# Expert phase: the down projection's second half computed from split float32r operands, with the extra remainder formed on GpSimd and the weight splitting re-cut into four pieces

A Trainium2 kernel in raw Bass, reviewed for correctness before it was run.

## The reference

~~~python
import numpy as np
import jax
import jax.numpy as jnp
def _softmax(x, axis=-1):
    return jax.nn.softmax(x, axis=axis)
def _gelu(x):
    return jax.nn.gelu(x, approximate=True)
def _silu(x):
    return jax.nn.silu(x)
def _sigmoid(x):
    return jax.nn.sigmoid(x)
def _layernorm(x, axis=-1, eps=1e-05):
    m = jnp.mean(x, axis=axis, keepdims=True)
    v = jnp.var(x, axis=axis, keepdims=True)
    return (x - m) / jnp.sqrt(v + eps)
def _scatter_add(tgt, idx, src, axis=0):
    return tgt.at[idx].add(src)
def _segment_sum(src, seg, n):
    return jax.ops.segment_sum(src, seg, n)
kernel_name = 'mk_hybrid_d1_jaxref_r8_981449'
def setup_inputs(seed: int=0):
    np.random.seed(seed)
    _w = jnp.asarray
    def _L0_attn_a_setup():
        import jax, jax.numpy as jnp
        import numpy as np
        D_MODEL = 128
        N_HEAD = 16
        HEAD_SIZE = D_MODEL // N_HEAD
        LAYER_ID = 12
        N_LAYER = 24
        HEAD_SIZE_DIVISOR = 8
        TM_DIM = 32
        TD_DIM = 64
        B, T = (4, 128)
        EPS = 1e-05 * HEAD_SIZE_DIVISOR ** 2
        def _wkv6(r, k, v, w, u):
            Bc, Tc, H, K = r.shape
            wdec = jnp.exp(-jnp.exp(w))
            def step(S, inp):
                r_t, k_t, v_t, wd_t = inp
                kv = k_t[:, :, :, None] * v_t[:, :, None, :]
                y = jnp.einsum('bhk,bhkj->bhj', r_t, S + u[None, :, :, None] * kv)
                S = S * wd_t[:, :, :, None] + kv
                return (S, y)
            S0 = jnp.zeros((Bc, H, K, K), r.dtype)
            xs = (jnp.swapaxes(r, 0, 1), jnp.swapaxes(k, 0, 1), jnp.swapaxes(v, 0, 1), jnp.swapaxes(wdec, 0, 1))
            _, ys = jax.lax.scan(step, S0, xs)
            return jnp.swapaxes(ys, 0, 1).reshape(Bc, Tc, H * K)
        key = jax.random.key(seed)
        ks = jax.random.split(key, 12)
        C = D_MODEL
        r0 = LAYER_ID / (N_LAYER - 1)
        r1 = 1.0 - LAYER_ID / N_LAYER
        ddd = np.arange(C, dtype=np.float64) / C
        time_maa_x = (1.0 - ddd ** r1).astype(np.float32)
        time_maa_w = (1.0 - ddd ** r1).astype(np.float32)
        time_maa_k = (1.0 - ddd ** r1).astype(np.float32)
        time_maa_v = (1.0 - (ddd ** r1 + 0.3 * r0)).astype(np.float32)
        time_maa_r = (1.0 - ddd ** (0.5 * r1)).astype(np.float32)
        time_maa_g = (1.0 - ddd ** (0.5 * r1)).astype(np.float32)
        n = np.arange(C, dtype=np.float64)
        time_decay = (-6.0 + 5.0 * (n / (C - 1)) ** (0.7 + 1.3 * r0)).astype(np.float32)
        zig = ((n + 1) % 3 - 1) * 0.1
        time_faaaa = (r0 * (1 - n / (C - 1)) + zig).astype(np.float32).reshape(N_HEAD, HEAD_SIZE)
        s = 1.0 / np.sqrt(C)
        inp = {'x': jax.random.normal(ks[0], (B, T, C), jnp.float32), 'time_maa_x': jnp.asarray(time_maa_x), 'time_maa_w': jnp.asarray(time_maa_w), 'time_maa_k': jnp.asarray(time_maa_k), 'time_maa_v': jnp.asarray(time_maa_v), 'time_maa_r': jnp.asarray(time_maa_r), 'time_maa_g': jnp.asarray(time_maa_g), 'time_maa_w1': jax.random.uniform(ks[1], (C, TM_DIM * 5), jnp.float32, -0.01, 0.01), 'time_maa_w2': jax.random.uniform(ks[2], (5, TM_DIM, C), jnp.float32, -0.01, 0.01), 'time_decay': jnp.asarray(time_decay), 'time_decay_w1': jax.random.uniform(ks[3], (C, TD_DIM), jnp.float32, -0.01, 0.01), 'time_decay_w2': jax.random.uniform(ks[4], (TD_DIM, C), jnp.float32, -0.01, 0.01), 'time_faaaa': jnp.asarray(time_faaaa), 'W_r': jax.random.normal(ks[5], (C, C), jnp.float32) * s, 'W_k': jax.random.normal(ks[6], (C, C), jnp.float32) * s, 'W_v': jax.random.normal(ks[7], (C, C), jnp.float32) * s, 'W_g': jax.random.normal(ks[8], (C, C), jnp.float32) * s, 'W_o': jax.random.normal(ks[9], (C, C), jnp.float32) * s, 'ln_gamma': jnp.ones((C,), jnp.float32), 'ln_beta': jnp.zeros((C,), jnp.float32)}
        return inp
    _L0_attn_a_in = _L0_attn_a_setup()
    def _L0_attn_b_setup():
        import math
        import jax, jax.numpy as jnp
        import numpy as np
        B, S, D, H = (2, 256, 128, 16)
        HD = D // H
        LAMBDA_MAX = 0.5
        AMP_EPS = 1e-06
        def _amp_norm(t):
            a = jax.nn.softplus(t)
            return a / jnp.sqrt(jnp.mean(a * a, axis=-1, keepdims=True) + AMP_EPS)
        key = jax.random.key(seed)
        ks = jax.random.split(key, 8)
        x = jax.random.normal(ks[0], (B, S, D), jnp.float32)
        w = lambda k, std: std * jax.random.normal(k, (D, D), jnp.float32)
        return {'x': x, 'Wq': w(ks[1], 0.02), 'Wk': w(ks[2], 0.02), 'Wv': w(ks[3], 0.02), 'Wo': w(ks[4], 0.02), 'Wqp': w(ks[5], 0.005), 'Wkp': w(ks[6], 0.005), 'lambda_raw': jnp.full((H,), float(np.arctanh(0.5)), jnp.float32)}
    _L0_attn_b_in = _L0_attn_b_setup()
    def _L0_ffn_setup():
        import jax, jax.numpy as jnp
        import numpy as np
        B, S, H, E, K = (4, 256, 128, 8, 2)
        key = jax.random.key(seed)
        k0, k1, k2, k3 = jax.random.split(key, 4)
        x = jax.random.normal(k0, (B, S, H), dtype=jnp.float32)
        router_w = jax.random.normal(k1, (E, H), dtype=jnp.float32) * np.float32(1.0 / np.sqrt(H))
        xav1 = np.float32(np.sqrt(2.0 / (2 * H + H)))
        w1 = jax.random.normal(k2, (E, 2 * H, H), dtype=jnp.float32) * xav1
        w2 = jax.random.normal(k3, (E, H, 2 * H), dtype=jnp.float32) * xav1
        return {'x': x, 'router_w': router_w, 'w1': w1, 'w2': w2}
    _L0_ffn_in = _L0_ffn_setup()
    _d = {'L0_attn_a_x': _L0_attn_a_in['x'], 'L0_attn_a_time_maa_x': _L0_attn_a_in['time_maa_x'], 'L0_attn_a_time_maa_w': _L0_attn_a_in['time_maa_w'], 'L0_attn_a_time_maa_k': _L0_attn_a_in['time_maa_k'], 'L0_attn_a_time_maa_v': _L0_attn_a_in['time_maa_v'], 'L0_attn_a_time_maa_r': _L0_attn_a_in['time_maa_r'], 'L0_attn_a_time_maa_g': _L0_attn_a_in['time_maa_g'], 'L0_attn_a_time_maa_w1': _L0_attn_a_in['time_maa_w1'], 'L0_attn_a_time_maa_w2': _L0_attn_a_in['time_maa_w2'], 'L0_attn_a_time_decay': _L0_attn_a_in['time_decay'], 'L0_attn_a_time_decay_w1': _L0_attn_a_in['time_decay_w1'], 'L0_attn_a_time_decay_w2': _L0_attn_a_in['time_decay_w2'], 'L0_attn_a_time_faaaa': _L0_attn_a_in['time_faaaa'], 'L0_attn_a_W_r': _L0_attn_a_in['W_r'], 'L0_attn_a_W_k': _L0_attn_a_in['W_k'], 'L0_attn_a_W_v': _L0_attn_a_in['W_v'], 'L0_attn_a_W_g': _L0_attn_a_in['W_g'], 'L0_attn_a_W_o': _L0_attn_a_in['W_o'], 'L0_attn_a_ln_gamma': _L0_attn_a_in['ln_gamma'], 'L0_attn_a_ln_beta': _L0_attn_a_in['ln_beta'], 'L0_attn_b_Wq': _L0_attn_b_in['Wq'], 'L0_attn_b_Wk': _L0_attn_b_in['Wk'], 'L0_attn_b_Wv': _L0_attn_b_in['Wv'], 'L0_attn_b_Wo': _L0_attn_b_in['Wo'], 'L0_attn_b_Wqp': _L0_attn_b_in['Wqp'], 'L0_attn_b_Wkp': _L0_attn_b_in['Wkp'], 'L0_attn_b_lambda_raw': _L0_attn_b_in['lambda_raw'], 'L0_ffn_router_w': _L0_ffn_in['router_w'], 'L0_ffn_w1': _L0_ffn_in['w1'], 'L0_ffn_w2': _L0_ffn_in['w2']}
    _x0 = _d['L0_attn_a_x']
    _d['L0_attn_a_x'] = jax.random.normal(jax.random.fold_in(jax.random.key(seed), 1), (8, 512, 128), dtype=_x0.dtype)
    del _x0
    return _d
def reference(L0_attn_a_x, L0_attn_a_time_maa_x, L0_attn_a_time_maa_w, L0_attn_a_time_maa_k, L0_attn_a_time_maa_v, L0_attn_a_time_maa_r, L0_attn_a_time_maa_g, L0_attn_a_time_maa_w1, L0_attn_a_time_maa_w2, L0_attn_a_time_decay, L0_attn_a_time_decay_w1, L0_attn_a_time_decay_w2, L0_attn_a_time_faaaa, L0_attn_a_W_r, L0_attn_a_W_k, L0_attn_a_W_v, L0_attn_a_W_g, L0_attn_a_W_o, L0_attn_a_ln_gamma, L0_attn_a_ln_beta, L0_attn_b_Wq, L0_attn_b_Wk, L0_attn_b_Wv, L0_attn_b_Wo, L0_attn_b_Wqp, L0_attn_b_Wkp, L0_attn_b_lambda_raw, L0_ffn_router_w, L0_ffn_w1, L0_ffn_w2):
    def _L0_attn_a_ref(x, time_maa_x, time_maa_w, time_maa_k, time_maa_v, time_maa_r, time_maa_g, time_maa_w1, time_maa_w2, time_decay, time_decay_w1, time_decay_w2, time_faaaa, W_r, W_k, W_v, W_g, W_o, ln_gamma, ln_beta):
        import jax, jax.numpy as jnp
        import numpy as np
        D_MODEL = 128
        N_HEAD = 16
        HEAD_SIZE = D_MODEL // N_HEAD
        LAYER_ID = 12
        N_LAYER = 24
        HEAD_SIZE_DIVISOR = 8
        TM_DIM = 32
        TD_DIM = 64
        B, T = (4, 128)
        EPS = 1e-05 * HEAD_SIZE_DIVISOR ** 2
        def _wkv6(r, k, v, w, u):
            Bc, Tc, H, K = r.shape
            wdec = jnp.exp(-jnp.exp(w))
            def step(S, inp):
                r_t, k_t, v_t, wd_t = inp
                kv = k_t[:, :, :, None] * v_t[:, :, None, :]
                y = jnp.einsum('bhk,bhkj->bhj', r_t, S + u[None, :, :, None] * kv)
                S = S * wd_t[:, :, :, None] + kv
                return (S, y)
            S0 = jnp.zeros((Bc, H, K, K), r.dtype)
            xs = (jnp.swapaxes(r, 0, 1), jnp.swapaxes(k, 0, 1), jnp.swapaxes(v, 0, 1), jnp.swapaxes(wdec, 0, 1))
            _, ys = jax.lax.scan(step, S0, xs)
            return jnp.swapaxes(ys, 0, 1).reshape(Bc, Tc, H * K)
        Bc, Tc, C = x.shape
        H, K = (N_HEAD, HEAD_SIZE)
        xs = jnp.pad(x, ((0, 0), (1, 0), (0, 0)))[:, :-1]
        xx = xs - x
        xxx = x + xx * time_maa_x
        m = jnp.tanh(xxx @ time_maa_w1).reshape(Bc, Tc, 5, TM_DIM)
        m = jnp.einsum('btfe,fec->fbtc', m, time_maa_w2)
        mw, mk, mv, mr, mg = (m[0], m[1], m[2], m[3], m[4])
        xw = x + xx * (time_maa_w + mw)
        xk = x + xx * (time_maa_k + mk)
        xv = x + xx * (time_maa_v + mv)
        xr = x + xx * (time_maa_r + mr)
        xg = x + xx * (time_maa_g + mg)
        r = xr @ W_r
        k = xk @ W_k
        v = xv @ W_v
        g = jax.nn.silu(xg @ W_g)
        w = time_decay + jnp.tanh(xw @ time_decay_w1) @ time_decay_w2
        y = _wkv6(r.reshape(Bc, Tc, H, K), k.reshape(Bc, Tc, H, K), v.reshape(Bc, Tc, H, K), w.reshape(Bc, Tc, H, K), time_faaaa)
        yg = y.reshape(Bc, Tc, H, K)
        mu = jnp.mean(yg, axis=-1, keepdims=True)
        var = jnp.mean((yg - mu) ** 2, axis=-1, keepdims=True)
        yn = ((yg - mu) / jnp.sqrt(var + EPS)).reshape(Bc, Tc, C)
        yn = yn * ln_gamma + ln_beta
        return yn * g @ W_o
    def _L0_attn_b_ref(x, Wq, Wk, Wv, Wo, Wqp, Wkp, lambda_raw):
        import math
        import jax, jax.numpy as jnp
        import numpy as np
        B, S, D, H = (2, 256, 128, 16)
        HD = D // H
        LAMBDA_MAX = 0.5
        AMP_EPS = 1e-06
        def _amp_norm(t):
            a = jax.nn.softplus(t)
            return a / jnp.sqrt(jnp.mean(a * a, axis=-1, keepdims=True) + AMP_EPS)
        b, s, d = x.shape
        split = lambda t: t.reshape(b, s, H, HD)
        q = split(x @ Wq)
        k = split(x @ Wk)
        v = split(x @ Wv)
        scale = 1.0 / math.sqrt(HD)
        scores_dot = jnp.einsum('bihd,bjhd->bhij', q, k) * scale
        q_amp = _amp_norm(q)
        k_amp = _amp_norm(k)
        q_phi = math.pi * jnp.tanh(split(x @ Wqp))
        k_phi = math.pi * jnp.tanh(split(x @ Wkp))
        q_cos = q_amp * jnp.cos(q_phi)
        q_sin = q_amp * jnp.sin(q_phi)
        k_cos = k_amp * jnp.cos(k_phi)
        k_sin = k_amp * jnp.sin(k_phi)
        scores_phase = (jnp.einsum('bihd,bjhd->bhij', q_cos, k_cos) + jnp.einsum('bihd,bjhd->bhij', q_sin, k_sin)) * scale
        lam = (LAMBDA_MAX * jnp.tanh(lambda_raw))[None, :, None, None]
        scores = scores_dot + lam * scores_phase
        causal = jnp.tril(jnp.ones((s, s), bool))
        scores = jnp.where(causal[None, None], scores, -jnp.inf)
        attn = jax.nn.softmax(scores, axis=-1)
        out = jnp.einsum('bhij,bjhd->bihd', attn, v).reshape(b, s, d)
        return out @ Wo
    def _L0_ffn_ref(x, router_w, w1, w2):
        import jax, jax.numpy as jnp
        import numpy as np
        B, S, H, E, K = (4, 256, 128, 8, 2)
        bsz, seq, hidden = x.shape
        n_experts = w1.shape[0]
        tokens = x.reshape(-1, hidden)
        T = tokens.shape[0]
        logits = tokens @ router_w.T
        topv, topi = jax.lax.top_k(logits, K)
        w = jax.nn.softmax(topv, axis=-1).astype(tokens.dtype)
        gate = jnp.zeros((T, n_experts), tokens.dtype).at[jnp.arange(T)[:, None], topi].add(w)
        out = jnp.zeros_like(tokens)
        for e in range(n_experts):
            h = jax.nn.gelu(tokens @ w1[e].T, approximate=False)
            y = h @ w2[e].T
            out = out + gate[:, e:e + 1] * y
        return out.reshape(bsz, seq, hidden)
    x = L0_attn_a_x
    x = x + _L0_attn_a_ref(_layernorm(x, axis=-1), L0_attn_a_time_maa_x, L0_attn_a_time_maa_w, L0_attn_a_time_maa_k, L0_attn_a_time_maa_v, L0_attn_a_time_maa_r, L0_attn_a_time_maa_g, L0_attn_a_time_maa_w1, L0_attn_a_time_maa_w2, L0_attn_a_time_decay, L0_attn_a_time_decay_w1, L0_attn_a_time_decay_w2, L0_attn_a_time_faaaa, L0_attn_a_W_r, L0_attn_a_W_k, L0_attn_a_W_v, L0_attn_a_W_g, L0_attn_a_W_o, L0_attn_a_ln_gamma, L0_attn_a_ln_beta)
    x = x + _L0_ffn_ref(_layernorm(x, axis=-1), L0_ffn_router_w, L0_ffn_w1, L0_ffn_w2)
    x = x + _L0_attn_b_ref(_layernorm(x, axis=-1), L0_attn_b_Wq, L0_attn_b_Wk, L0_attn_b_Wv, L0_attn_b_Wo, L0_attn_b_Wqp, L0_attn_b_Wkp, L0_attn_b_lambda_raw)
    x = x + _L0_ffn_ref(_layernorm(x, axis=-1), L0_ffn_router_w, L0_ffn_w1, L0_ffn_w2)
    return x
_drawn_inputs = setup_inputs
def setup_inputs(seed=0):
    import zlib
    import numpy as np
    out = dict(_drawn_inputs(seed))
    spreads = {'L0_attn_a_ln_gamma': (1.0, 0.2),
     'L0_attn_a_ln_beta': (0.0, 0.1),
     'L0_attn_b_lambda_raw': (0.5493061542510986, 0.6)}
    factors = {'L0_attn_a_time_maa_x': 5.281,
     'L0_attn_a_time_maa_w': 8.0,
     'L0_attn_a_time_maa_w1': 3.332,
     'L0_attn_a_time_maa_w2': 2.963,
     'L0_attn_a_time_decay_w1': 8.0,
     'L0_attn_a_time_decay_w2': 8.0,
     'L0_attn_b_Wq': 8.0,
     'L0_attn_b_Wk': 8.0,
     'L0_attn_b_Wv': 3.003,
     'L0_attn_b_Wo': 3.333,
     'L0_attn_b_Wqp': 8.0,
     'L0_attn_b_Wkp': 8.0}
    for name, (base, spread) in spreads.items():
        noise = np.random.default_rng([zlib.crc32(name.encode()), seed]).standard_normal(out[name].shape)
        drawn = base * np.exp(spread * noise) if base else spread * noise
        out[name] = jnp.asarray(drawn.astype(out[name].dtype))
    for name, factor in factors.items():
        out[name] = (out[name] * factor).astype(out[name].dtype)
    return out
~~~

## The kernel before

This version passed the check below.

Parts that the change does not touch are left out, as marked.

~~~python
from contextlib import ExitStack
import numpy as np
import concourse.bass as bass
from concourse import mybir
ALU = mybir.AluOpType
ACT = mybir.ActivationFunctionType
F32 = mybir.dt.float32
F32R = mybir.dt.float32r
BF16 = mybir.dt.bfloat16
AX_X = mybir.AxisListType.X
P = 128
NB = 8
T = 512
TC = T // P
NT = NB * TC
C = 128
H = 16
HD = C // H
NE = 8
PI = float(np.nextafter(np.float32(np.pi), np.float32(0)))
LAMBDA_MAX = 0.5
AMP_EPS = 1e-6
MIX_TERMS = (0, 1, 2, 3, 4)
HC = 2
LN_EPS = 1e-5
GN_EPS = 1e-5 * 8 ** 2
LOWEST = -3e38
EXPERT_SHAPES = dict(router=[P, NE], w1=[P, NE * HC * P], w2=[P, NE * HC * C])
def constants():
# ... lines 30 to 41 left out
    return {
        "selections": sel,
        "ident": np.eye(P, dtype=np.float32),
        "codes": np.tile(np.arange(NE, 0, -1, dtype=np.float32), (P, TC)),
    }
def layout(inputs):
# ... lines 48 to 60 left out
    out = {
# ... lines 62 to 72 left out
        "lambda_raw": np.tile(t["lambda_raw"], HD)[:, None],
# ... lines 74 to 78 left out
class Loaded:
    def __init__(self, nc, ctx, name, **shapes):
        self.landed = ctx.enter_context(nc.semaphore(f"{name}_landed"))
        self.full = 16 * len(shapes)
        self.tiles = [ctx.enter_context(nc.sbuf_tensor(f"{name}_{n}", shape, F32)) for n, shape in shapes.items()]
    def load(self, sp, *sources):
        for tile, source in zip(self.tiles, sources):
            sp.dma_start(tile[:, 0:source.shape[1]], source).then_inc(self.landed, 16)
    def wait(self, engine):
        engine.wait_ge(self.landed, self.full)
class Rows:
    def __init__(self, nc, ctx):
        def sb(name, shape):
            return ctx.enter_context(nc.sbuf_tensor(name, shape, F32))
        self.x, self.ident = sb("x_rows", [P, NT * C]), sb("identity", [P, P])
        self.minus_half, self.codes = sb("minus_half", [P, TC]), sb("expert_codes", [P, TC * NE])
        self.loaded = ctx.enter_context(nc.semaphore("loaded"))
        self.rest_loaded = ctx.enter_context(nc.semaphore("rest_loaded"))
        self.started = ctx.enter_context(nc.semaphore("started"))
def load(nc, aps, rows, mixing, experts, attention):
    EARLY = 2 * T
# ... lines 100 to 176 left out
def rwkv_phase(nc, x, ident, minus_half, rest_loaded, started, loads):
    J = HD
    HALF = P // 2
    ORDER = [0, 2, 4, 6, 1, 3, 5, 7]
    PROD, BY_ACT, BY_DVE = 8, 6, 2
    BONUS, SCALED, GATED, STEPS = 1, 2, 3, 3
    SUMS = 3
    with ExitStack() as ctx:
        def sb(name, shape, dt=F32):
            return ctx.enter_context(nc.sbuf_tensor(f"rwkv_{name}", shape, dt))
        def ps(name, shape=(P, T), dt=F32):
            return ctx.enter_context(nc.psum_tensor(f"rwkv_{name}", list(shape), dt))
        def sem(name):
            return ctx.enter_context(nc.semaphore(f"rwkv_{name}"))
        W_LORA1, W_LORA2, W_DECAY1, W_DECAY2 = 0, 160, 800, 864
        W_K, W_V, W_R, W_G, W_O = 992, 1120, 1248, 1376, 1504
        w, col, sel, spread_f32 = loads.tiles
        MAA_X, MAA, DECAY, U, GAMMA, BETA = 0, 1, 6, 7, 8, 9
        SUM_HEAD, MEAN_HEAD, CENTRE = 64, 64 + P, 64 + 2 * P
# ... lines 196 to 261 left out
        def _(pe):
# ... lines 263 to 338 left out
            def centre(b):
                pe.wait_ge(y_copied, b + 1)
                mm(ps_y[:], sel[:, CENTRE:CENTRE + P], y[:], start=True, stop=True).then_inc(s_done, 1)
            def variance(b):
                pe.wait_ge(square_ready, b + 1)
# ... lines 344 to 396 left out
        def _(act):
# ... lines 398 to 433 left out
            def tail(b, slot):
                if slot == 1:
                    wait(sum_done, b * SUMS + 3)
                    fn(y[:], ps_y[:], ACT.Copy).then_inc(y_copied, 1)
                if slot == 2:
                    wait(s_done, b * 4 + 2)
                    fn(square[:], ps_y[:], ACT.Square).then_inc(square_ready, 1)
                if slot == 5:
                    wait(y_order, b * STEPS + SCALED)
# ... lines 443 to 511 left out
        def _(v):
# ... lines 513 to 519 left out
            def front(b, s, slot, first=False):
                p = lambda n: ps_p[n % 2]
                if slot == 0:
                    v.wait_ge(xT_ready, b + 1)
                    tt(xx[:], xT[:, 0:T], ps_t[:], ALU.subtract).then_inc(xx_ready, 1)
                    v.wait_ge(xx_ready, b * 2 + 1)
                    stt(xxx[:], xx[:], col[:, MAA_X:MAA_X + 1], xT[:, 1:T + 1], ALU.mult, ALU.add).then_inc(xx_ready, 1)
# ... lines 527 to 533 left out
                if slot == 6:
                    v.wait_ge(v_rounded, b + 1)
                    tt(v_low[:, s, :], p(5)[:], v_high[:, s, :].bitcast(F32), ALU.subtract).then_inc(dve_free, 1)
                if slot == 7:
                    v.wait_ge(tanh_g_ready, b + 1)
                    stt(gate[:, s, :], tanh_g[:], 1.0, p(7)[:], ALU.add, ALU.mult).then_inc(dve_free, 1)
            def tail(b, s, slot):
# ... lines 541 to 543 left out
                if slot == 5:
                    v.wait_ge(inv_ready, b + 1)
                    tt(z[:], ps_y[:], inv_std[:], ALU.mult).then_inc(y_order, 1)
                if slot == 6:
                    v.wait_ge(z_shifted, b + 1)
# ... lines 549 to 595 left out
def attention_stage(nc, x, ident, minus_half, started, loads):
    UH, FR, ROWS = H // 2, 24, 96
    PIECES, TILES = 20, 22
    SLOTS = range(PIECES)
    SCALE = HD ** -0.5
    PLACE = {0: (0, 4 * P), 1: (4 * P, 3 * P), 3: (7 * P, P), 2: (8 * P, 2 * P)}
    PT = 10 * P
    LAST = NB - 1
    FULL = 7 * T
    STACK, KEPT = 4 * 16, 2 * 16
    FIRST = [0, 3, 4, 1, 5, 6, 7, 2]
    TURN_OF = {b: n for n, b in enumerate(FIRST)}
# ... lines 608 to 619 left out
    TURN = {use: n for n, use in enumerate(order)}
    MAXIMA = []
# ... lines 622 to 627 left out
    with ExitStack() as ctx:
        def sb(name, shape, dt=F32):
            return ctx.enter_context(nc.sbuf_tensor(f"attn_{name}", shape, dt))
        def ps(name, shape, dt=F32):
            return ctx.enter_context(nc.psum_tensor(f"attn_{name}", list(shape), dt))
        def sem(name):
            return ctx.enter_context(nc.semaphore(f"attn_{name}"))
        w, mean_head, mask_f32, col = loads.tiles
        W_Q, W_K, W_QP, W_KP, W_V, W_O = (n * P for n in range(6))
        LAMBDA, ONE, EPS, QUARTER = (slice(n, n + 1) for n in (0, 2, 3, 4))
        scratch = [nc.dram_tensor(f"attn_kept{b}", (2, 6, HD, H, T), F32, kind="Internal").ap() for b in range(NB)]
        value_kept = [nc.dram_tensor(f"attn_values{b}", (P, FULL), F32, kind="Internal").ap() for b in range(NB)]
        norm = Norm(nc, sb, sem, x, minus_half, started)
        with ExitStack() as before_stacks:
            early = [before_stacks.enter_context(nc.sbuf_tensor(f"attn_early{s}", [P, UH, T], F32)) for s in range(2)]
# ... lines 643 to 668 left out
        LAMBDA_READY, COLUMNS_READY, CAST = 1, 2, 3
# ... lines 670 to 678 left out
        SIZE, EXP, LOG, SQUARE, INVERSE, SOFT_STEPS = 1, 2, 3, 4, 5, 5
        AMP_STEPS = 3
# ... lines 681 to 701 left out
        def _(sp):
# ... lines 703 to 706 left out
            def fetch(b, part):
                if part == 0:
                    sp.wait_ge(stored[b], 16)
                    for s in range(2):
                        sp.wait_ge(low_ready[s], 3 * (b - 1))
                    sp.wait_ge(v_ready, b - 1)
                at = slice(0, 3 * T) if part == 0 else slice(3 * T, FULL)
                sp.dma_start(value[b % 2][:].rearrange("p n t -> p (n t)")[:, at],
                             value_kept[b][:, at]).then_inc(loaded[b % 2], 16)
            def keep(b, s, part):
                if part == 0:
                    sp.wait_ge(high_ready[s], 3 * b + 3)
                else:
                    sp.wait_ge(low_ready[s], 3 * b + 3)
                at = slice(3 * part, 3 * part + 3)
                sp.dma_start(scratch[b][s].rearrange("n d h t -> (d h) n t")[:, at, :],
# ... lines 723 to 733 left out
            def refill(b, q, half):
                if (q, half) == (0, 0):
                    for s in range(2):
                        sp.wait_ge(kept[s], KEPT * (b + 2))
                sp.wait_ge(h_done, (b * 2 + q) * PIECES + 10 * half + 10)
                stack_heads(b + 1, q, half)
            for s in range(2):
# ... lines 741 to 783 left out
        def _(pe):
# ... lines 785 to 820 left out
            def scores_for_maximum(u, m):
# ... lines 822 to 825 left out
                def tiles(m):
                    t, _, heads = MAXIMA[m]
                    return ps_g[(u * TILES + m) % 3][:, 0:heads * (t + 1) * P].rearrange("p (h k) -> p h k", h=heads)
                def free(m):
                    if u * TILES + m >= 3:
                        pe.wait_ge(g_free, u * TILES + m - 2)
                def score(m, i, **flags):
                    t, h, _ = MAXIMA[m]
                    return mm(tiles(m)[:, i, :], stack[0][q][0:ROWS, h + i, t * P:(t + 1) * P],
                              stack[1][q][0:ROWS, h + i, 0:(t + 1) * P], **flags)
                def close(m, i):
                    t = MAXIMA[m][0]
                    return mm(tiles(m)[:, i, t * P:(t + 1) * P], ident_b[:], mask[:], start=False, stop=True)
                if part == 0:
                    free(m)
# ... lines 841 to 844 left out
                elif part <= 2:
                    i = part - 1
                    for two in (m - i, m - i + 1):
                        if i == 0:
                            free(two)
                        score(two, i, start=True, stop=False)
                    first, second = close(m - i, i), close(m - i + 1, i)
                    if i == 1:
                        first.then_inc(g_done, 1)
                        second.then_inc(g_done, 1)
                else:
                    free(m)
# ... lines 857 to 867 left out
            def scores(b, q, k):
                u = b * 2 + q
                n = u * PIECES + k
                if k % 10 == 0:
                    pe.wait_ge(neg_max_landed[k // 10], (u + 1) * 32)
                def tile(at, h, j):
                    width = T - j * P
                    return mm(ps_h[n % 3][:, at:at + width], stack[1][q][:, h, j * P:(j + 1) * P],
                              stack[0][q][:, h, j * P:T], start=True, stop=True)
                if n >= 3:
# ... lines 878 to 984 left out
        def _(act):
# ... lines 986 to 991 left out
            def phase(n):
                act.wait_ge(phase_done, n + 1)
                if FIRST[n] == 2:
                    for s in range(2):
                        act.wait_ge(low_ready[s], 3)
                fn(sides(home(FIRST[n]))[:, :, 2, :], ps_p[:], ACT.Tanh).then_inc(tanh_done, 1)
            def phase_size(n):
# ... lines 999 to 1026 left out
            def inverse(b, s):
                act.wait_ge(f_free, TURN[f"A{s}", b] + 1)
                fn(soft[:, s, :], soft[:, s, :], ACT.Exp, scale=-0.5).then_inc(soft_step[s], 1)
            def high(b, s, part):
                if part:
                    act.wait_ge(amp_step[s], b * AMP_STEPS + 1 + part)
# ... lines 1033 to 1039 left out
            def exponentials(b, q, k):
                n = (b * 2 + q) * PIECES + k
                g = 2 * q + k // 10
                if k % 10 == 0 and b * 4 + g >= 2:
# ... lines 1044 to 1046 left out
                if k % 5 in (0, 2):
                    fn(out[:, h, 0:4 * P], ps_h[n % 3], ACT.Exp, scale=SCALE).then_inc(exp_done, 1)
                elif k % 5 in (1, 3):
                    fn(out[:, h, 4 * P:8 * P], ps_h[n % 3], ACT.Exp, scale=SCALE).then_inc(exp_done, 1)
                else:
                    h = k // 5 * 2 % 4
                    fn(out[:, h:h + 2, 8 * P:10 * P], ps_h[n % 3].rearrange("p (h n) -> p h n", h=2),
                       ACT.Exp, scale=SCALE).then_inc(exp_done, 1)
            def take_output(b, q):
# ... lines 1056 to 1073 left out
            def features(b, k):
# ... lines 1075 to 1088 left out
                if k == 9:
                    high(b, 0, 0)
                if k == 10:
                    exponential_of_size(b, 1)
                if k == 12:
                    log_of_sum(b, 1)
                if k == 14:
                    high(b, 0, 1)
                if k == 16:
                    high(b, 0, 2)
                if k == 18:
                    squares(b, 1)
                if k == 20:
                    high(b, 1, 0)
                if k == 26:
                    log_of_mean(b, 1)
                if k == 27:
                    inverse(b, 1)
                if k == 34:
                    high(b, 1, 1)
                if k == 36:
                    high(b, 1, 2)
            def between(b, q, k):
                g, at = 2 * q + k // 10, k % 10
# ... lines 1113 to 1138 left out
                if b == 0 and q == 0 and k in (0, 1):
                    for part in range(3):
                        high(1, k, part)
            loads.wait(act)
            nc.scalar.preload_act_table_set("silu_and_others")
# ... lines 1144 to 1146 left out
            for n in range(NB):
# ... lines 1148 to 1155 left out
                if n in (4, 5):
                    for part in range(3):
                        high(0, n - 4, part)
                circle(n)
                if n == 3:
# ... lines 1161 to 1193 left out
            turned_output(LAST)
        @block.gpsimd
        def _(pool):
            def place_values(b):
# ... lines 1198 to 1203 left out
                to = v_ones[:, b % 2].rearrange("p t (q h) c -> p (t q) h c", q=2)
                source = (values_of(0) if b == 0 else value[b % 2][:, 6, :]).rearrange("p (n h d) -> p n h d", h=UH, d=HD)
                nc.gpsimd.tensor_copy(to[:, :, 0:4, 0:HD], source[:, :, 0:4, :])
                nc.gpsimd.tensor_copy(to[:, :, 4:8, 16:16 + HD], source[:, :, 4:8, :]).then_inc(v_ready, 1)
            def zero_above(b, g):
                pool.wait_ge(exp_done, (b * 4 + g + 1) * 10)
                for j in range(TC):
                    at = PLACE[j][0]
                    tile = probs[:, g % 2, :, at:at + P]
                    nc.gpsimd.affine_select(out=tile, in_=tile, compare_op=ALU.is_ge, fill=0.0, base=0,
                                            pattern=[[0, 4], [1, P]], channel_multiplier=-1).then_inc(masked, 1)
            for s in range(2):
                nc.gpsimd.memset(parts[s][:, 0, :].bitcast(F32), float(s)).then_inc(filled, 1)
            norm.on_pool(pool, 0)
            norm.on_pool(pool, 1)
            def fill(s):
                pool.wait_ge(stored[3 + s], 16)
                nc.gpsimd.memset(late[s][64:P].bitcast(F32), float(s)).then_inc(filled, 1)
                pool.wait_ge(filled, 2 + s + 1)
            for n in range(2, NB):
# ... lines 1224 to 1229 left out
            for s in range(2):
                nc.gpsimd.memset(v_ones[:, s], 0.0).then_inc(filled, 1)
                pool.wait_ge(filled, 4 + 2 * s + 1)
                each = v_ones[:, s].rearrange("p t (q h) c -> p (t q) h c", q=2)
                nc.gpsimd.memset(each[:, :, 0:4, HD:HD + 1], 1.0)
                nc.gpsimd.memset(each[:, :, 4:8, 16 + HD:16 + HD + 1], 1.0).then_inc(filled, 1)
                pool.wait_ge(filled, 4 + 2 * s + 2)
                place_values(s)
# ... lines 1238 to 1243 left out
        def _(v):
# ... lines 1245 to 1264 left out
            def scale_circle(b, s, part):
# ... lines 1266 to 1269 left out
                tt(one, one, amp[:, s, :], ALU.mult).then_inc(amp_step[s], 1)
            def low(b, s, part):
                v.wait_ge(high_ready[s], 3 * b + part + 1)
                tt(parts[s][:, 3 + part, :], value[b % 2][:, 3 * s + part, :], parts[s][:, part, :].bitcast(F32),
                   ALU.subtract).then_inc(low_ready[s], 1)
            def take_maxima(u, m):
                t, h, heads = MAXIMA[m]
# ... lines 1277 to 1283 left out
            def split_maxima(name, b, u):
                half = int(name.endswith("b"))
                v.wait_ge(neg_high, 2 * u + half + 1)
                stt(neg_max[half][:, 1, :], ps_f[0:4 * TC, 0:P], -1.0, neg_max[half][:, 0, :].bitcast(F32), ALU.mult,
                    ALU.subtract).then_inc(neg_low, 1)
                v.wait_ge(neg_low, 2 * u + half + 1)
                v.sem_inc(f_free, 1)
# ... lines 1291 to 1307 left out
            def features(b, k):
# ... lines 1309 to 1316 left out
                if k == 13:
                    low(b, 0, 0)
                if k == 15:
                    softplus(b, 1)
                if k == 16:
                    low(b, 0, 1)
                if k == 18:
                    low(b, 0, 2)
                if k == 22:
                    low(b, 1, 0)
                if k == 30:
                    amplitude(b, 1)
# ... lines 1329 to 1332 left out
                if k == 36:
                    low(b, 1, 1)
                if k == 38:
                    low(b, 1, 2)
            def between(b, q, k):
                g, at = 2 * q + k // 10, k % 10
# ... lines 1339 to 1357 left out
                if b == 0 and q == 0 and k in (2, 3):
                    for part in range(3):
                        low(1, k - 2, part)
            norm.statistics(v, 0)
            loads.wait(v)
# ... lines 1363 to 1373 left out
            for n in range(NB):
# ... lines 1375 to 1388 left out
                if n in (4, 5):
                    for part in range(3):
                        low(0, n - 4, part)
            take(0, range(11))
            for s in range(2):
# ... lines 1394 to 1412 left out
def moe_phase(nc, phase, rows, loads, sources=None):
    x, ident, minus_half, codes, started = rows.x, rows.ident, rows.minus_half, rows.codes, rows.started
    HT = HC * T
    GATE_STEPS = 16
    EARLY = 4
    PIECES = 4
    PIECE = NE * HC * P // PIECES
    WEIGHED_AT = {3: [0], 4: [1, 2], 5: [3, 4]}
    WHEN = {
# ... lines 1422 to 1432 left out
    OUT_SLOT, ADD_SLOT = 5, 6
    def due(stage, b, e):
        return [c for c in WHEN if WHEN[c][stage] == (b, e)]
    def gates_due(b, e):
        return [(c, n) for c in WHEN for n, place in enumerate(WHEN[c]["gates"]) if place == (b, e)]
    def sums_through(g):
        return g // NE * (NE - 1) + g % NE
    with ExitStack() as ctx:
        def sb(name, shape, dt=F32):
            return ctx.enter_context(nc.sbuf_tensor(f"{phase}_{name}", shape, dt))
        def ps(name, shape=(P, 512), dt=F32):
            return ctx.enter_context(nc.psum_tensor(f"{phase}_{name}", list(shape), dt))
        def sem(name):
            return ctx.enter_context(nc.semaphore(f"{phase}_{name}"))
        scratch = [nc.dram_tensor(f"{phase}_gates{s}", (NE * TC, P), F32, kind="Internal").ap() for s in range(2)]
        router, w1_cols, w2_cols = loads.tiles
        w1_high = sb("w1_high", [P, NE * HC * P], F32R)
        w1_low = sb("w1_low", [P, NE * HC * P], F32R)
        norm = Norm(nc, sb, sem, x, minus_half, started)
        xT = sb("xT", [P, T])
        x_high = sb("x_high", [P, 3, T], F32R)
        x_low = sb("x_low", [P, 3, T], F32R)
        logits = sb("logits", [P, TC, NE])
        code = sb("code", [P, TC, NE])
        first = sb("first", [P, TC, NE])
        second = sb("second", [P, TC, NE])
        rest = sb("rest", [P, TC, NE])
        top = sb("top", [P, 4, TC])
        gap = sb("gap_of_two", [P, TC])
        tanh_gap = sb("tanh_gap", [P, TC])
        share = sb("share", [P, 2, TC])
        gate = sb("gate", [P, NE, TC])
        gate_rows = sb("gate_rows", [NE * TC, P])
        gate_all = sb("gate_all", [P, 2, NE, T])
        hidden = sb("hidden", [P, 2, HT])
        hidden_high = sb("hidden_high", [P, 2, T], F32R)
        hidden_low = sb("hidden_low", [P, 2, T], F32R)
        w2_high = sb("w2_high", [P, NE * C], F32R)
        w2_low = sb("w2_low", [P, NE * C], F32R)
        early_y = sb("early_y", [P, EARLY, T])
        gated = sb("gated", [P, 3, T])
        total = sb("total", [P, 2, T])
        ps_t = ps("ps_t")
        ps_r = ps("ps_r")
        ps_h = [[ps(f"ps_h{s}{k}") for k in range(HC)] for s in range(2)]
        ps_y = [ps(f"ps_y{s}") for s in range(2)]
        rounded, split = sem("rounded"), sem("split")
        W1_STEP, W2_STEP = (1, 3, 4, 5), (2, 6)
        low_ready, y_kept = sem("low_ready"), sem("y_kept")
        transposed = sem("transposed")
        x_high_ready, x_low_ready = sem("x_high_ready"), sem("x_low_ready")
        logits_done = sem("logits_done")
        gate_order = sem("gate_order")
        tanh_ready = sem("tanh_ready")
        gate_turned = sem("gate_turned")
        gate_rows_ready = sem("gate_rows_ready")
        gate_kept = sem("gate_kept")
        gate_landed = [[sem(f"gate_landed{s}{half}") for half in range(2)] for s in range(2)]
        up_done = sem("up_done")
        gelu_done = sem("gelu_done")
        down_done = sem("down_done")
        gated_ready = sem("gated_ready")
        summed = sem("summed")
        out_turned = sem("out_turned")
        added = sem("added")
        def w1_piece(n):
            return slice(n * PIECE, (n + 1) * PIECE)
        def w2_first_halves(n):
            half = slice(n * NE // 2, (n + 1) * NE // 2)
            return (w2_cols[:].rearrange("p (e k c) -> p e k c", e=NE, k=HC)[:, half, 0, :],
                    w2_high[:].rearrange("p (e c) -> p e c", e=NE)[:, half, :],
                    w2_low[:].rearrange("p (e c) -> p e c", e=NE)[:, half, :])
        block = ctx.enter_context(nc.Block())
        @block.sync
        def _(sp):
            if sources is not None:
                loads.load(sp, *sources)
            for c in range(NB):
                sp.wait_ge(gate_rows_ready, c + 1)
                sp.dma_start(scratch[c % 2], gate_rows[:]).then_inc(gate_kept, 16)
                sp.wait_ge(gate_kept, 16 * (c + 1))
                if c >= 2:
                    sp.wait_ge(gated_ready, NE * (c - 1))
                for e in range(NE):
                    row = scratch[c % 2][e * TC:(e + 1) * TC, :].rearrange("t p -> (t p)")
                    sp.dma_start(gate_all[:, c % 2, e, :], row.partition_broadcast(P)).then_inc(gate_landed[c % 2][e // 4], 16)
        @block.tensor
        def _(pe):
# ... lines 1521 to 1541 left out
            def up(g):
# ... lines 1543 to 1545 left out
                if c == 0 and e % 2 == 0:
                    pe.wait_ge(split, W1_STEP[e // 2])
                for k in range(HC):
                    if g >= 2:
                        pe.wait_ge(gelu_done, (g - 2) * HC + k + 1)
                    cols = slice((e * HC + k) * P, (e * HC + k + 1) * P)
                    out = ps_h[g % 2][k]
                    mm(out[:], w1_high[:, cols], x_high[:, c % 3, :], start=True, stop=False)
                    mm(out[:], w1_high[:, cols], x_low[:, c % 3, :], start=False, stop=False)
                    mm(out[:], w1_low[:, cols], x_high[:, c % 3, :], start=False, stop=True).then_inc(up_done, 1)
            def down(g):
                e, s = g % NE, g % 2
                if 2 <= g < EARLY + 2:
                    pe.wait_ge(y_kept, g - 1)
                elif g >= 2:
                    pe.wait_ge(gated_ready, g - 1)
                first, second = slice(e * C, (e + 1) * C), slice((e * HC + 1) * C, (e * HC + 2) * C)
                pe.wait_ge(gelu_done, g * HC + 2)
                mm(ps_y[s][:], w2_cols[:, second], hidden[:, s, T:], start=True, stop=False)
                pe.wait_ge(low_ready, g + 1)
                if g in (0, NE // 2):
                    pe.wait_ge(split, W2_STEP[g // (NE // 2)])
                mm(ps_y[s][:], w2_low[:, first], hidden_high[:, s, :], start=False, stop=False)
                mm(ps_y[s][:], w2_high[:, first], hidden_high[:, s, :], start=False, stop=False)
                mm(ps_y[s][:], w2_high[:, first], hidden_low[:, s, :], start=False, stop=True).then_inc(down_done, 1)
            def turn_out(b):
                pe.wait_ge(summed, (b + 1) * (NE - 1))
                pe.wait_ge(x_low_ready, min(b + 3, NB - 1) + 1)
                if b >= 1:
                    pe.wait_ge(added, b)
                for t in range(TC):
                    last = nc.tensor.transpose(ps_t[:, t * P:(t + 1) * P], total[:, b % 2, t * P:(t + 1) * P], ident[:])
                last.then_inc(out_turned, 1)
            turn(0)
            loads.wait(pe)
            route(0)
            up(0)
            up(1)
            for b in range(NB):
                for e in range(NE):
# ... lines 1586 to 1601 left out
        def _(act):
            fn = nc.scalar.activation
            def copies(c):
                act.wait_ge(transposed, c + 1)
                if c >= 1:
                    act.wait_ge(logits_done, c)
                nc.scalar.copy(xT[:], ps_t[:])
                if c >= 3:
                    act.wait_ge(up_done, (c - 2) * NE * HC)
                nc.scalar.copy(x_high[:, c % 3, :], ps_t[:]).then_inc(x_high_ready, 1)
            def halve_gap(c):
                act.wait_ge(gate_order, c * GATE_STEPS + 9)
                fn(tanh_gap[:], gap[:], ACT.Tanh, scale=0.5).then_inc(tanh_ready, 1)
            def copy_gate(c):
                act.wait_ge(gate_turned, c + 1)
                if c >= 1:
                    act.wait_ge(gate_kept, 16 * c)
                nc.scalar.copy(gate_rows[:], ps_r[0:NE * TC, P:2 * P]).then_inc(gate_rows_ready, 1)
            def gelu(g):
                s = g % 2
                if g >= 2:
                    act.wait_ge(down_done, g - 1)
                act.wait_ge(up_done, g * HC + 1)
                fn(hidden[:, s, 0:T], ps_h[s][0][:], ACT.Gelu)
                fn(hidden_high[:, s, :], ps_h[s][0][:], ACT.Gelu).then_inc(gelu_done, 1)
                act.wait_ge(up_done, g * HC + 2)
                fn(hidden[:, s, T:], ps_h[s][1][:], ACT.Gelu).then_inc(gelu_done, 1)
            def round_w1(n):
                nc.scalar.copy(w1_high[:, w1_piece(n)], w1_cols[:, w1_piece(n)]).then_inc(rounded, 1)
            def round_w2(n):
                source, high, _ = w2_first_halves(n)
                nc.scalar.copy(high, source).then_inc(rounded, 1)
            def keep_y(g):
                act.wait_ge(down_done, g + 1)
                nc.scalar.copy(early_y[:, g, :], ps_y[g % 2][:]).then_inc(y_kept, 1)
            nc.scalar.preload_act_table_set("gelu_and_others")
            copies(0)
            loads.wait(act)
            round_w1(0)
            round_w2(0)
            for n in range(1, PIECES):
                round_w1(n)
            round_w2(1)
            for b in range(NB):
                for e in range(NE):
                    g = b * NE + e
                    gelu(g)
                    if g == 0:
                        halve_gap(0)
                    if g == 1:
                        copy_gate(0)
                    if 2 <= g < EARLY + 2:
                        keep_y(g - 2)
                    for c in due("copies", b, e):
                        copies(c)
                    for c, n in gates_due(b, e):
                        if n == 3:
                            halve_gap(c)
                    for c in due("fold", b, e):
                        copy_gate(c)
        @block.gpsimd
        def _(pool):
            norm.on_pool(pool, 0)
            for b in range(NB):
                for e in range(NE):
                    for c in due("stats", b, e):
                        norm.on_pool(pool, c)
        @block.vector
        def _(v):
            tt, ts, tr = nc.vector.tensor_tensor, nc.vector.tensor_scalar, nc.vector.tensor_reduce
            stt = nc.vector.scalar_tensor_tensor
            wide = lambda column: column.unsqueeze(2).broadcast_to([P, TC, NE])
            codes_by_tile = codes[:].rearrange("p (t e) -> p t e", t=TC)
            def low_x(c):
                v.wait_ge(x_high_ready, c + 1)
                if c >= 3:
                    v.wait_ge(up_done, (c - 2) * NE * HC)
                tt(x_low[:, c % 3, :], ps_t[:], x_high[:, c % 3, :].bitcast(F32), ALU.subtract).then_inc(x_low_ready, 1)
            def scale(c):
                norm.scale(v, c, (transposed, c) if c else None)
            def gates(c, part):
# ... lines 1683 to 1697 left out
                if part == 2:
# ... lines 1699 to 1702 left out
                    v.wait_ge(gate_order, at + 8)
                    tt(gap[:], top[:, 2, :], top[:, 0, :], ALU.subtract).then_inc(gate_order, 1)
                    tt(second[:], rest[:], wide(top[:, 2, :]), ALU.is_equal).then_inc(gate_order, 1)
                if part == 3:
                    v.wait_ge(gate_order, at + 10)
                    tt(code[:], second[:], codes_by_tile, ALU.mult).then_inc(gate_order, 1)
                    v.wait_ge(gate_order, at + 11)
                    tr(top[:, 3, :], code[:], AX_X, ALU.max).then_inc(gate_order, 1)
# ... lines 1711 to 1713 left out
                if part == 4:
                    v.wait_ge(gate_order, at + 13)
                    if c >= 1:
                        v.wait_ge(gate_turned, c)
                    tt(second[:], code[:], wide(top[:, 3, :]), ALU.is_equal)
                    tt(first[:], first[:], wide(share[:, 0, :]), ALU.mult).then_inc(gate_order, 1)
                    v.wait_ge(gate_order, at + 14)
                    tt(second[:], second[:], wide(share[:, 1, :]), ALU.mult).then_inc(gate_order, 1)
                    v.wait_ge(gate_order, at + 15)
                    tt(gate[:].rearrange("p e t -> p t e"), first[:], second[:], ALU.add).then_inc(gate_order, 1)
            def weigh(g):
                b, e = g // NE, g % NE
                v.wait_ge(gate_landed[b % 2][e // 4], 64 * (b // 2 + 1))
                if g < EARLY:
                    v.wait_ge(y_kept, g + 1)
                else:
                    v.wait_ge(down_done, g + 1)
                if e == 0 and b >= 2:
                    v.wait_ge(out_turned, b - 1)
                if g >= 4:
                    v.wait_ge(summed, sums_through(g - 3))
                out = total[:, b % 2, :] if e == 0 else gated[:, g % 3, :]
                y = early_y[:, g, :] if g < EARLY else ps_y[g % 2][:]
                tt(out, y, gate_all[:, b % 2, e, :], ALU.mult).then_inc(gated_ready, 1)
            def accumulate(g):
                b, e = g // NE, g % NE
                if e == 0:
                    return
                v.wait_ge(gated_ready, g + 1)
                if e >= 2:
                    v.wait_ge(summed, sums_through(g - 1))
                tt(total[:, b % 2, :], total[:, b % 2, :], gated[:, g % 3, :], ALU.add).then_inc(summed, 1)
            def add(b):
                v.wait_ge(out_turned, b + 1)
                rows_of = x[:, b * T:(b + 1) * T]
                tt(rows_of, rows_of, ps_t[:], ALU.add).then_inc(added, 1)
            def split_w1(n):
                v.wait_ge(rounded, W1_STEP[n])
                cols = w1_piece(n)
                tt(w1_low[:, cols], w1_cols[:, cols], w1_high[:, cols].bitcast(F32), ALU.subtract).then_inc(split, 1)
            def split_w2(n):
                v.wait_ge(rounded, W2_STEP[n])
                source, high, low = w2_first_halves(n)
                tt(low, source, high.bitcast(F32), ALU.subtract).then_inc(split, 1)
            def low_hidden(g):
                s = g % 2
                v.wait_ge(gelu_done, g * HC + 1)
                if g >= 2:
                    v.wait_ge(down_done, g - 1)
                tt(hidden_low[:, s, :], hidden[:, s, 0:T], hidden_high[:, s, :].bitcast(F32),
                   ALU.subtract).then_inc(low_ready, 1)
            norm.on_vector(v, 0)
            low_x(0)
            loads.wait(v)
            split_w1(0)
            split_w2(0)
            for part in range(3):
                gates(0, part)
            split_w1(1)
            for part in (3, 4):
                gates(0, part)
            for b in range(NB):
                for e in range(NE):
                    g = b * NE + e
                    low_hidden(g)
                    if g == 0:
                        split_w1(2)
                    if g == 1:
                        split_w1(3)
                        split_w2(1)
                    for earlier in WEIGHED_AT.get(g, [g - 1] if g >= 6 else []):
                        weigh(earlier)
                        if earlier >= 1:
                            accumulate(earlier - 1)
                    for c in due("stats", b, e):
                        norm.statistics(v, c)
                    for c in due("scale", b, e):
                        scale(c)
                    for c in due("copies", b, e):
                        low_x(c)
                    for c, n in gates_due(b, e):
                        gates(c, n)
                    if e == ADD_SLOT and b >= 1:
                        add(b - 1)
            accumulate(NB * NE - 2)
# ... lines 1799 to 1801 left out
def program(nc, aps, out):
    with ExitStack() as ctx:
# ... lines 1804 to 1816 left out
        stored = ctx.enter_context(nc.semaphore("stored"))
# ... lines 1818 to 1822 left out
def kernel(**inputs):
# ... lines 1824 to 1827 left out
    aps = {n: nc.dram_tensor(f"in_{n}", a.shape, F32, kind="ExternalInput").ap() for n, a in arrays.items()}
    out = nc.dram_tensor("out_rows", (P, NT * C), F32, kind="ExternalOutput").ap()
    program(nc, aps, out)
    got = run_bass_kernel_spmd(nc, [{f"in_{n}": a for n, a in arrays.items()}], core_ids=[0])
    rows = got.results[0]["out_rows"]
    return rows.reshape(P, NT, C).transpose(1, 0, 2).reshape(NB, T, C)
~~~

## The change

The down projection of each expert used float32r high/low products for the first 128 hidden units and one plain fp32 matmul for the second 128. This version gives the second half the same three-product form, so every matmul of `down` runs on float32r operands. `w2` is rounded and split in four pieces of two experts each, interleaved with the pieces of `w1`. ScalarE writes a rounded Gelu for both halves, VectorE forms the first half's remainder, and the otherwise lightly loaded GpSimd forms the second half's in `second_low`.

~~~diff
--- before.py
+++ after.py
@@ -1464,22 +1464,22 @@
         gate = sb("gate", [P, NE, TC])
         gate_rows = sb("gate_rows", [NE * TC, P])
         gate_all = sb("gate_all", [P, 2, NE, T])
         hidden = sb("hidden", [P, 2, HT])
-        hidden_high = sb("hidden_high", [P, 2, T], F32R)
-        hidden_low = sb("hidden_low", [P, 2, T], F32R)
-        w2_high = sb("w2_high", [P, NE * C], F32R)
-        w2_low = sb("w2_low", [P, NE * C], F32R)
+        hidden_high = sb("hidden_high", [P, 2, HT], F32R)
+        hidden_low = sb("hidden_low", [P, 2, HT], F32R)
+        w2_high = sb("w2_high", [P, NE * HC * C], F32R)
+        w2_low = sb("w2_low", [P, NE * HC * C], F32R)
         early_y = sb("early_y", [P, EARLY, T])
         gated = sb("gated", [P, 3, T])
         total = sb("total", [P, 2, T])
         ps_t = ps("ps_t")
         ps_r = ps("ps_r")
         ps_h = [[ps(f"ps_h{s}{k}") for k in range(HC)] for s in range(2)]
         ps_y = [ps(f"ps_y{s}") for s in range(2)]
         rounded, split = sem("rounded"), sem("split")
-        W1_STEP, W2_STEP = (1, 3, 4, 5), (2, 6)
-        low_ready, y_kept = sem("low_ready"), sem("y_kept")
+        W1_STEP, W2_STEP = (1, 3, 5, 7), (2, 4, 6, 8)
+        low_ready, second_low_ready, y_kept = sem("low_ready"), sem("second_low_ready"), sem("y_kept")
         transposed = sem("transposed")
         x_high_ready, x_low_ready = sem("x_high_ready"), sem("x_low_ready")
         logits_done = sem("logits_done")
         gate_order = sem("gate_order")
@@ -1496,13 +1496,10 @@
         out_turned = sem("out_turned")
         added = sem("added")
         def w1_piece(n):
             return slice(n * PIECE, (n + 1) * PIECE)
-        def w2_first_halves(n):
-            half = slice(n * NE // 2, (n + 1) * NE // 2)
-            return (w2_cols[:].rearrange("p (e k c) -> p e k c", e=NE, k=HC)[:, half, 0, :],
-                    w2_high[:].rearrange("p (e c) -> p e c", e=NE)[:, half, :],
-                    w2_low[:].rearrange("p (e c) -> p e c", e=NE)[:, half, :])
+        def w2_piece(n):
+            return slice(n * NE * HC * C // PIECES, (n + 1) * NE * HC * C // PIECES)
         block = ctx.enter_context(nc.Block())
         @block.sync
         def _(sp):
             if sources is not None:
@@ -1558,17 +1555,20 @@
                 if 2 <= g < EARLY + 2:
                     pe.wait_ge(y_kept, g - 1)
                 elif g >= 2:
                     pe.wait_ge(gated_ready, g - 1)
-                first, second = slice(e * C, (e + 1) * C), slice((e * HC + 1) * C, (e * HC + 2) * C)
+                first, second = (slice((e * HC + k) * C, (e * HC + k + 1) * C) for k in range(HC))
+                if g < NE and e % 2 == 0:
+                    pe.wait_ge(split, W2_STEP[e // 2])
+                pe.wait_ge(low_ready, g + 1)
+                mm(ps_y[s][:], w2_low[:, first], hidden_high[:, s, 0:T], start=True, stop=False)
+                mm(ps_y[s][:], w2_high[:, first], hidden_high[:, s, 0:T], start=False, stop=False)
+                mm(ps_y[s][:], w2_high[:, first], hidden_low[:, s, 0:T], start=False, stop=False)
                 pe.wait_ge(gelu_done, g * HC + 2)
-                mm(ps_y[s][:], w2_cols[:, second], hidden[:, s, T:], start=True, stop=False)
-                pe.wait_ge(low_ready, g + 1)
-                if g in (0, NE // 2):
-                    pe.wait_ge(split, W2_STEP[g // (NE // 2)])
-                mm(ps_y[s][:], w2_low[:, first], hidden_high[:, s, :], start=False, stop=False)
-                mm(ps_y[s][:], w2_high[:, first], hidden_high[:, s, :], start=False, stop=False)
-                mm(ps_y[s][:], w2_high[:, first], hidden_low[:, s, :], start=False, stop=True).then_inc(down_done, 1)
+                mm(ps_y[s][:], w2_low[:, second], hidden_high[:, s, T:], start=False, stop=False)
+                mm(ps_y[s][:], w2_high[:, second], hidden_high[:, s, T:], start=False, stop=False)
+                pe.wait_ge(second_low_ready, g + 1)
+                mm(ps_y[s][:], w2_high[:, second], hidden_low[:, s, T:], start=False, stop=True).then_inc(down_done, 1)
             def turn_out(b):
                 pe.wait_ge(summed, (b + 1) * (NE - 1))
                 pe.wait_ge(x_low_ready, min(b + 3, NB - 1) + 1)
                 if b >= 1:
@@ -1622,27 +1622,25 @@
                 if g >= 2:
                     act.wait_ge(down_done, g - 1)
                 act.wait_ge(up_done, g * HC + 1)
                 fn(hidden[:, s, 0:T], ps_h[s][0][:], ACT.Gelu)
-                fn(hidden_high[:, s, :], ps_h[s][0][:], ACT.Gelu).then_inc(gelu_done, 1)
+                fn(hidden_high[:, s, 0:T], ps_h[s][0][:], ACT.Gelu).then_inc(gelu_done, 1)
                 act.wait_ge(up_done, g * HC + 2)
-                fn(hidden[:, s, T:], ps_h[s][1][:], ACT.Gelu).then_inc(gelu_done, 1)
+                fn(hidden[:, s, T:], ps_h[s][1][:], ACT.Gelu)
+                fn(hidden_high[:, s, T:], ps_h[s][1][:], ACT.Gelu).then_inc(gelu_done, 1)
             def round_w1(n):
                 nc.scalar.copy(w1_high[:, w1_piece(n)], w1_cols[:, w1_piece(n)]).then_inc(rounded, 1)
             def round_w2(n):
-                source, high, _ = w2_first_halves(n)
-                nc.scalar.copy(high, source).then_inc(rounded, 1)
+                nc.scalar.copy(w2_high[:, w2_piece(n)], w2_cols[:, w2_piece(n)]).then_inc(rounded, 1)
             def keep_y(g):
                 act.wait_ge(down_done, g + 1)
                 nc.scalar.copy(early_y[:, g, :], ps_y[g % 2][:]).then_inc(y_kept, 1)
             nc.scalar.preload_act_table_set("gelu_and_others")
             copies(0)
             loads.wait(act)
-            round_w1(0)
-            round_w2(0)
-            for n in range(1, PIECES):
+            for n in range(PIECES):
                 round_w1(n)
-            round_w2(1)
+                round_w2(n)
             for b in range(NB):
                 for e in range(NE):
                     g = b * NE + e
                     gelu(g)
@@ -1660,11 +1658,19 @@
                     for c in due("fold", b, e):
                         copy_gate(c)
         @block.gpsimd
         def _(pool):
+            def second_low(g):
+                s = g % 2
+                pool.wait_ge(gelu_done, (g + 1) * HC)
+                if g >= 2:
+                    pool.wait_ge(down_done, g - 1)
+                nc.gpsimd.tensor_tensor(hidden_low[:, s, T:], hidden[:, s, T:], hidden_high[:, s, T:].bitcast(F32),
+                                        ALU.subtract).then_inc(second_low_ready, 1)
             norm.on_pool(pool, 0)
             for b in range(NB):
                 for e in range(NE):
+                    second_low(b * NE + e)
                     for c in due("stats", b, e):
                         norm.on_pool(pool, c)
         @block.vector
         def _(v):
@@ -1752,16 +1758,16 @@
                 cols = w1_piece(n)
                 tt(w1_low[:, cols], w1_cols[:, cols], w1_high[:, cols].bitcast(F32), ALU.subtract).then_inc(split, 1)
             def split_w2(n):
                 v.wait_ge(rounded, W2_STEP[n])
-                source, high, low = w2_first_halves(n)
-                tt(low, source, high.bitcast(F32), ALU.subtract).then_inc(split, 1)
+                cols = w2_piece(n)
+                tt(w2_low[:, cols], w2_cols[:, cols], w2_high[:, cols].bitcast(F32), ALU.subtract).then_inc(split, 1)
             def low_hidden(g):
                 s = g % 2
                 v.wait_ge(gelu_done, g * HC + 1)
                 if g >= 2:
                     v.wait_ge(down_done, g - 1)
-                tt(hidden_low[:, s, :], hidden[:, s, 0:T], hidden_high[:, s, :].bitcast(F32),
+                tt(hidden_low[:, s, 0:T], hidden[:, s, 0:T], hidden_high[:, s, 0:T].bitcast(F32),
                    ALU.subtract).then_inc(low_ready, 1)
             norm.on_vector(v, 0)
             low_x(0)
             loads.wait(v)
@@ -1775,13 +1781,12 @@
             for b in range(NB):
                 for e in range(NE):
                     g = b * NE + e
                     low_hidden(g)
-                    if g == 0:
-                        split_w1(2)
-                    if g == 1:
-                        split_w1(3)
-                        split_w2(1)
+                    if g < 3:
+                        split_w2(g + 1)
+                    if g < 2:
+                        split_w1(g + 2)
                     for earlier in WEIGHED_AT.get(g, [g - 1] if g >= 6 else []):
                         weigh(earlier)
                         if earlier >= 1:
                             accumulate(earlier - 1)
~~~

## The check

The check is the build for the chip, then a run in the instruction-level simulator with its race detector on. The run must end, and the outputs must be finite and agree with the reference within bounds. The ways it can end:

A. it passes
B. a data race: two accesses to the same memory (SBUF, PSUM or DRAM) that nothing orders, a PSUM bank conflict among them
C. a semaphore race: a wait that different increments can meet, or an increment or clear that is not ordered with a wait and can change what the wait sees
D. deadlock or hang: instructions wait on each other for ever, whether the build finds the cycle, the simulator stops, or the run times out
E. NaN or inf turns up in an output or on the way
F. wrong values: finite, but they differ from the reference by more than the check allows
G. a read of memory that was never written or still holds another tile's data, or an access out of bounds
H. the build refuses the kernel: no space, an operand or instruction that the hardware rules do not allow, or a check of the builder such as low-precision accumulation
I. the chip stops the program with an error

## The review, before the run

**Weight split counts.** ScalarE now runs `round_w1(n)` and `round_w2(n)` alternately, so `rounded` reaches 1, 3, 5, 7 after the `w1` pieces and 2, 4, 6, 8 after the `w2` pieces. These are the new `W1_STEP` and `W2_STEP`.

PE reuses the same tables against `split`, so VectorE must split in the same order. Before the loop it runs `split_w1(0)`, `split_w2(0)`, `split_w1(1)`, giving 1, 2, 3. At g=0 it runs `split_w2(1)`, `split_w1(2)`, giving 4, 5. At g=1 it runs `split_w2(2)`, `split_w1(3)`, giving 6, 7. At g=2 it runs `split_w2(3)`, giving 8. The order matches.

A piece is 2048/4 = 512 columns, which is two experts of HC*C = 256. The wait `if g < NE and e % 2 == 0` therefore covers each piece at its first use. The slices `(e * HC + k) * C` agree with the old `second` slice of `w2_cols`.

**`hidden_high`, second half.** ScalarE writes it, and `gelu_done` is attached to this later of the two activations. PE reads it after `gelu_done >= g*HC + 2`, GpSimd after `(g + 1) * HC`, which is the same number. The rewrite at g+2 waits for `down_done >= g+1`. That increment sits on the last matmul of `down(g)`, itself behind `second_low_ready >= g+1`, so GpSimd's reads of `hidden` and `hidden_high` are finished too.

**`hidden_high`, first half.** Inside `down`, PE no longer waits on `gelu_done` before reading it. The order is ScalarE to VectorE (`gelu_done`, g*HC+1), then VectorE to PE (`low_ready`, g+1). The same kind of chain already covers `x_high` and `w2_high`.

**`hidden_low`.** VectorE writes columns 0:T and GpSimd writes T:, so they are disjoint. Both wait `down_done >= g-1` from g=2, which means `down(g-2)` is complete. `second_low` runs 64 times with one increment each, and PE's largest wait is 64. The new semaphore has one incrementing engine.

**PSUM.** `start=True` moves to the first of six matmuls on `ps_y[s]`, and `stop=True` stays on the last. The waits on `y_kept` or `gated_ready` still come before the first write. Up(g+2) overwrites `ps_h[s][1]` only after `gelu_done`, now attached to the second activation reading that bank.

**Deadlock.** GpSimd now stands in the chain, and its queue also holds `norm.on_pool(c)`. At slot g it needs `gelu(g)` and `down(g-2)`. VectorE's `statistics(c)` in that slot already follows `low_hidden(g)`, which needs the first half of `gelu(g)` and the same `down(g-2)`. The only new requirement is the k=1 half of `up(g)`, issued directly after k=0.

In the other direction, `down(g)` needs `second_low(g)`, which queues behind `on_pool` of slots up to g-1. VectorE's statistics there need only `down(g-2)` or earlier through `weigh`. No cycle closes. In the first trips all rounding precedes `gelu(0)`, and `split` reaches 8 at g=2, before `down(6)` needs it.

**Space.** The four grown tensors add 4 × 4 KiB per partition. The visible tensors of the phase come to about 121 KiB, the rows to 17 and the expert loads to 16. The Trainium skill's SBUF page gives about 208 KiB usable. The omitted norm tiles and other loads would have to exceed about 54 KiB to break this.

**Uninitialised reads.** All four pieces of `w2_high` and `w2_low`, and both halves of `hidden_low`, are written before they are read.

**Numerics.** The second half drops only the low×low product, as the first half already does. The added error is of the same tiny order, so top-2 flips in the next router stay improbable.

**Least trusted place.** `nc.gpsimd.tensor_tensor(hidden_low[:, s, T:], ...)` writes a float32r output from GpSimd. The shown code has GpSimd touch float32r tiles only through `.bitcast(F32)` in memsets. The operation, shapes and SBUF-only operands are ordinary, and VectorE already issues the same instruction with this output dtype. A refusal would have to be engine-specific.

Chances: A 0.83, B 0.03, C 0.01, D 0.03, E 0.01, F 0.02, G 0.01, H 0.05, I 0.01.

Forecast: A

## The result

The version passed the check. It also gave the right result on a Trainium2 chip.

## Why

The check passed and the chip gave the right result. No run with a part left out is shown, so the orderings below are read from the code, and each slip named is not run.

**Weight pieces.** `split` is one counter shared by two kinds of piece, so its values mean something only if VectorE splits in the order ScalarE rounds. ScalarE's loop alternates `round_w1(n)` and `round_w2(n)`. VectorE reaches 1, 2, 3 before its loop, then 4 and 5 at g=0, 6 and 7 at g=1, and 8 at g=2, because `split_w2(g + 1)` stands before `split_w1(g + 2)`. With those two lines swapped, `split` would reach 4 after the third `w1` piece. The wait for `W2_STEP[1]` = 4 in `down(2)` would then no longer by itself show that `w2_low` for experts 2 and 3 was written. There `pe.wait_ge(low_ready, g + 1)` would still hold the reads back, since `low_hidden(2)` follows `split_w2(1)` in VectorE's queue; the printed part of `up` shows no such second wait for the `w1` pieces.

**First half of `hidden_high`.** PE now reads it with no earlier wait on `gelu_done` in `down`. The order runs through VectorE: `v.wait_ge(gelu_done, g * HC + 1)`, then the subtraction that increments `low_ready`, then `pe.wait_ge(low_ready, g + 1)`. Within `down`, this wait is what orders the first `w2_low` product, which does not read `hidden_low` but needs the order all the same.

**Second half of `hidden_high`.** The second `gelu_done` increment sits on the later of two ScalarE activations. PE and GpSimd both wait for g*2 + 2. Left on the write to `hidden[:, s, T:]`, the increment would have come before the rounded copy was written.

**Reuse of the slots.** GpSimd writes `hidden_low[:, s, T:]` behind `pool.wait_ge(down_done, g - 1)`, so `down(g-2)` has finished with that slot. ScalarE rewrites `hidden` and `hidden_high` for g+2 after `down_done` reaches g+1. That increment belongs to the matmul placed after `pe.wait_ge(second_low_ready, g + 1)`, so GpSimd's reads are also over. Without that PE wait, the matmul could meet an unfinished remainder and ScalarE could overwrite GpSimd's inputs.

**Separate counter.** `second_low_ready` is incremented by GpSimd alone and `low_ready` by VectorE alone. Had both used `low_ready`, one engine's increment could have met the wait meant for the other.

**GpSimd in the chain.** Its queue holds `second_low(g)`, then the `on_pool` calls of slot g. For the steady trips, `on_pool` of slot g-1 can need VectorE work behind `weigh(g-2)`, which needs `down(g-2)`, and of `second_low` that needs nothing later than `second_low(g-2)`, earlier in the same queue. The visible waits close no cycle. The `Norm` class and part of PE's loop are left out, and the passing run covers them.

**PSUM group.** `start=True` is on the first of six matmuls and `stop=True` on the last. Keeping `start=True` on a later one would have cleared the accumulation state and lost the earlier products.

**Operands and numbers.** All four operand tensors grew to full width, and the build accepted GpSimd writing float32r. The second half omits only the product of the two remainders. The result was close enough, but the margin is not shown, and neither is any change in speed.

## On a chip

The Trainium skill's SBUF page says a VectorE instruction with two SBUF inputs and a GpSimd instruction that reads SBUF contend for a shared port, and that the second to start blocks until the first finishes. `low_hidden` and `second_low` may therefore delay each other, which a pass on values does not measure. Whether the simulator rounds float32r exactly as the chip does is supported by nothing shown, though the chip's result was right.

## The review in hindsight

The forecast of A was right. The deciding step was the reuse argument for `hidden_high`: the `down_done` increment lies "itself behind `second_low_ready >= g+1`, so GpSimd's reads of `hidden` and `hidden_high` are finished too." That brought the new reader under a wait that existed before the change. The count of `split` through 4, 5, 6, 7 and 8 showed that each value stands for the piece its waiter means. For the `w2` pieces the wait on `low_ready` gives the same order a second time, which the review did not mention.

The numerics step is weaker. "The added error is of the same tiny order" was argued from the form of the products, with no figure for float32r rounding or for the check's bounds; the result supports the conclusion but shows no margin. The doubt about GpSimd writing float32r was fairly stated, and no line printed above could have closed it beyond the same operation on VectorE.

## What to carry to other kernels

When an engine is added as a reader of a reused buffer, check that the wait guarding the next overwrite cannot be met before that engine has finished. Here it holds because PE waits for GpSimd before the matmul that signals the slot free. When one semaphore counts pieces of several kinds, write out its value after each increment and compare the producer's order with every wait. When an activation is added beside another that carries the increment, check that the increment is on the last one whose output the waiting engine reads.
